# Start the first output-projection chunk (x load, bias add, attention transpose and copy) inside the attention block, with the work-buffer pieces rearranged

A Trainium2 kernel in raw Bass, reviewed for correctness before it was run.

## The reference

~~~python
import numpy as np
import jax
import jax.numpy as jnp
def _softmax(x, axis=-1):
    return jax.nn.softmax(x, axis=axis)
def _gelu(x):
    return jax.nn.gelu(x, approximate=True)
def _silu(x):
    return jax.nn.silu(x)
def _sigmoid(x):
    return jax.nn.sigmoid(x)
def _layernorm(x, axis=-1, eps=1e-05):
    m = jnp.mean(x, axis=axis, keepdims=True)
    v = jnp.var(x, axis=axis, keepdims=True)
    return (x - m) / jnp.sqrt(v + eps)
def _scatter_add(tgt, idx, src, axis=0):
    return tgt.at[idx].add(src)
def _segment_sum(src, seg, n):
    return jax.ops.segment_sum(src, seg, n)
kernel_name = 'mk_seq_postln_d1_jaxref_r8_ae1b4d'
def setup_inputs(seed: int=0):
    np.random.seed(seed)
    _w = jnp.asarray
    def _L0_attn_setup():
        import jax, jax.numpy as jnp
        import numpy as np
        D_MODEL = 256
        H = 16
        D_K = D_MODEL // H
        key = jax.random.key(seed)
        ks = jax.random.split(key, 9)
        b, n, d = (2, 256, D_MODEL)
        s = 1.0 / np.sqrt(d)
        return {'x': jax.random.normal(ks[0], (b, n, d), jnp.float32), 'Wq': jax.random.normal(ks[1], (d, d), jnp.float32) * s, 'bq': jax.random.normal(ks[2], (d,), jnp.float32) * 0.01, 'Wk': jax.random.normal(ks[3], (d, d), jnp.float32) * s, 'bk': jax.random.normal(ks[4], (d,), jnp.float32) * 0.01, 'Wv': jax.random.normal(ks[5], (d, d), jnp.float32) * s, 'bv': jax.random.normal(ks[6], (d,), jnp.float32) * 0.01, 'Wo': jax.random.normal(ks[7], (d, d), jnp.float32) * s, 'bo': jax.random.normal(ks[8], (d,), jnp.float32) * 0.01}
    _L0_attn_in = _L0_attn_setup()
    def _L0_ffn_setup():
        import jax, jax.numpy as jnp
        import numpy as np
        B, S, H = (1, 128, 256)
        F = 128
        E = 16
        K = 2
        NS = 1
        ROUTE_SCALE = 1.0
        key = jax.random.key(seed)
        ks = jax.random.split(key, 8)
        def w(k, shape, fan_in):
            return jax.random.normal(k, shape, jnp.float32) * fan_in ** (-0.5)
        return {'hidden_states': jax.random.normal(ks[0], (B, S, H), jnp.float32), 'gate_w': w(ks[1], (H, E), H), 'expert_bias': jnp.zeros((E,), jnp.float32), 'shared_gate_w': w(ks[2], (H, F * NS), H), 'shared_up_w': w(ks[3], (H, F * NS), H), 'shared_down_w': w(ks[4], (F * NS, H), F * NS), 'experts_gate_up': w(ks[5], (E, H, 2 * F), H), 'experts_down': w(ks[6], (E, F, H), F)}
    _L0_ffn_in = _L0_ffn_setup()
    _d = {'L0_attn_x': _L0_attn_in['x'], 'L0_attn_Wq': _L0_attn_in['Wq'], 'L0_attn_bq': _L0_attn_in['bq'], 'L0_attn_Wk': _L0_attn_in['Wk'], 'L0_attn_bk': _L0_attn_in['bk'], 'L0_attn_Wv': _L0_attn_in['Wv'], 'L0_attn_bv': _L0_attn_in['bv'], 'L0_attn_Wo': _L0_attn_in['Wo'], 'L0_attn_bo': _L0_attn_in['bo'], 'L0_ffn_gate_w': _L0_ffn_in['gate_w'], 'L0_ffn_expert_bias': _L0_ffn_in['expert_bias'], 'L0_ffn_shared_gate_w': _L0_ffn_in['shared_gate_w'], 'L0_ffn_shared_up_w': _L0_ffn_in['shared_up_w'], 'L0_ffn_shared_down_w': _L0_ffn_in['shared_down_w'], 'L0_ffn_experts_gate_up': _L0_ffn_in['experts_gate_up'], 'L0_ffn_experts_down': _L0_ffn_in['experts_down']}
    _x0 = _d['L0_attn_x']
    _d['L0_attn_x'] = jax.random.normal(jax.random.fold_in(jax.random.key(seed), 1), (4, 1024, 256), dtype=_x0.dtype)
    del _x0
    return _d
def reference(L0_attn_x, L0_attn_Wq, L0_attn_bq, L0_attn_Wk, L0_attn_bk, L0_attn_Wv, L0_attn_bv, L0_attn_Wo, L0_attn_bo, L0_ffn_gate_w, L0_ffn_expert_bias, L0_ffn_shared_gate_w, L0_ffn_shared_up_w, L0_ffn_shared_down_w, L0_ffn_experts_gate_up, L0_ffn_experts_down):
    def _L0_attn_ref(x, Wq, bq, Wk, bk, Wv, bv, Wo, bo):
        import jax, jax.numpy as jnp
        import numpy as np
        D_MODEL = 256
        H = 16
        D_K = D_MODEL // H
        b, n, d = x.shape
        h, dk = (H, D_K)
        def split_heads(t):
            return t.reshape(b, n, h, dk).transpose(0, 2, 1, 3)
        q = split_heads(x @ Wq + bq)
        k = split_heads(x @ Wk + bk)
        v = split_heads(x @ Wv + bv)
        scores = jnp.einsum('bhqd,bhkd->bhqk', q, k) / jnp.sqrt(jnp.float32(dk))
        causal = jnp.tril(jnp.ones((n, n), dtype=bool))
        scores = jnp.where(causal[None, None], scores, -jnp.inf)
        attn = jax.nn.softmax(scores, axis=-1)
        out = jnp.einsum('bhqk,bhkd->bhqd', attn, v)
        out = out.transpose(0, 2, 1, 3).reshape(b, n, d)
        return out @ Wo + bo
    def _L0_ffn_ref(hidden_states, gate_w, expert_bias, shared_gate_w, shared_up_w, shared_down_w, experts_gate_up, experts_down):
        import jax, jax.numpy as jnp
        import numpy as np
        B, S, H = (1, 128, 256)
        F = 128
        E = 16
        K = 2
        NS = 1
        ROUTE_SCALE = 1.0
        b, s, h = hidden_states.shape
        x = hidden_states.reshape(-1, h)
        T = x.shape[0]
        router_logits = (x @ gate_w).astype(jnp.float32)
        scores = jax.nn.sigmoid(router_logits)
        _, selected = jax.lax.top_k(scores + expert_bias[None, :], K)
        top_scores = jnp.take_along_axis(scores, selected, axis=1)
        top_scores = top_scores / (top_scores.sum(-1, keepdims=True) + 1e-20)
        top_scores = top_scores * ROUTE_SCALE
        shared = jax.nn.silu(x @ shared_gate_w) * (x @ shared_up_w) @ shared_down_w
        comb = jnp.zeros((T, E), jnp.float32).at[jnp.arange(T)[:, None], selected].add(top_scores)
        routed = jnp.zeros_like(x)
        for e in range(E):
            gu = x @ experts_gate_up[e]
            g, u = jnp.split(gu, 2, axis=-1)
            routed = routed + comb[:, e:e + 1] * (jax.nn.silu(g) * u @ experts_down[e])
        return (shared + routed).reshape(b, s, h)
    x = L0_attn_x
    x = _layernorm(x + _L0_attn_ref(x, L0_attn_Wq, L0_attn_bq, L0_attn_Wk, L0_attn_bk, L0_attn_Wv, L0_attn_bv, L0_attn_Wo, L0_attn_bo), axis=-1)
    x = _layernorm(x + _L0_ffn_ref(x, L0_ffn_gate_w, L0_ffn_expert_bias, L0_ffn_shared_gate_w, L0_ffn_shared_up_w, L0_ffn_shared_down_w, L0_ffn_experts_gate_up, L0_ffn_experts_down), axis=-1)
    return x
_drawn_inputs = setup_inputs
def setup_inputs(seed=0):
    import zlib
    import numpy as np
    out = dict(_drawn_inputs(seed))
    spreads = {'L0_ffn_expert_bias': (0.0, 0.1)}
    factors = {'L0_attn_bq': 8.0, 'L0_attn_bk': 8.0}
    for name, (base, spread) in spreads.items():
        noise = np.random.default_rng([zlib.crc32(name.encode()), seed]).standard_normal(out[name].shape)
        drawn = base * np.exp(spread * noise) if base else spread * noise
        out[name] = jnp.asarray(drawn.astype(out[name].dtype))
    for name, factor in factors.items():
        out[name] = (out[name] * factor).astype(out[name].dtype)
    return out
~~~

## The kernel before

This version passed the check below.

Parts that the change does not touch are left out, as marked.

~~~python
from contextlib import ExitStack
import numpy as np
import concourse.bass as bass
from concourse import mybir
F32 = mybir.dt.float32
BF16 = mybir.dt.bfloat16
I32 = mybir.dt.int32
U32 = mybir.dt.uint32
ALU = mybir.AluOpType
ACT = mybir.ActivationFunctionType
AX = mybir.AxisListType
CONSTANTS = 7
P = 128
B, N, D = 4, 1024, 256
H, DK = 16, 16
DC = D // P
GH = 4
GROUPS = H // GH
GW = GH * DK
STEPS = B * GROUPS
CH = 512
HALVES = N // CH
CT = CH // P
NT = N // P
TILES = B * NT
E, F, TOPK = 16, 128, 2
EPS = 1e-5
NEG = -1e30
PRODUCTS = [(0, 0), (0, 1), (1, 0), (0, 2), (2, 0), (1, 1)]
KS = len(PRODUCTS) * DK
KM = KS + 3
UNITS = [(qc, kt) for qc in range(HALVES) for kt in range(CT * (qc + 1))]
NU = len(UNITS)
DIAG = [u for u, (qc, kt) in enumerate(UNITS) if kt >= CT * qc]
PSLOTS = 3
MAXES = []
# ... lines 37 to 41 left out
NM = len(MAXES)
NM0 = sum(m[0] < CT for m in MAXES)
STACKS = 3
RING = [4, 5, 7]
# ... lines 46 to 48 left out
STEP = """
# ... lines 50 to 61 left out
TURN_AFTER = 3
ORDER = attention_order()
RING_USERS = [item for item in ORDER if item[0] in ("max", "turn_max", "turn_out")]
# ... lines 65 to 83 left out
EARLY = [("max", n) for n in range(NM)]
EARLY.insert(NM0 + TURN_AFTER, ("turn_max", 0))
EARLY_BANKS = [6, 7]
EARLY_CHUNKS = 3
# ... lines 88 to 93 left out
CHUNKS = B * HALVES
SPLIT = (5, 3)
SECTIONS = len(SPLIT)
SEC_TILES = [CT * c for c in SPLIT]
SEC_BLOCKS = [t * TOPK + E for t in SEC_TILES]
SEC_PAIRS = [n // 2 for n in SEC_BLOCKS]
CHUNK_AT, TILE_AT, BLOCK_AT, PAIR_AT = [[sum(of[:g]) for g in range(SECTIONS + 1)]
                                        for of in (SPLIT, SEC_TILES, SEC_BLOCKS, SEC_PAIRS)]
MOST_TILES, MOST_BLOCKS = max(SEC_TILES), max(SEC_BLOCKS)
PAIRS = PAIR_AT[SECTIONS]
ROW = D + 4
TRASH = TOPK * TILES * P
TRASHES = 12
ZSLOTS = 8
ZS = 6
# ... lines 109 to 118 left out
FILLS = fills()
# ... lines 120 to 149 left out
def build(nc, x, xT, Wq, bq, Wk, bk, Wv, bv, Wo, bo, gate_w, expert_bias, sg_w, su_w, sd_w, gu_w, down_w, out):
    with ExitStack() as ctx:
        def sb(name, shape, dt):
            return ctx.enter_context(nc.sbuf_tensor(name, shape, dt))
        def sem(name):
            return ctx.enter_context(nc.semaphore(name))
        def dram(name, shape, dt):
            return nc.dram_tensor(name, shape, dt, kind="Internal").ap()
# ... lines 158 to 160 left out
        ps = ctx.enter_context(nc.psum_tensor("ps", [P, 8, CH], F32))
# ... lines 162 to 192 left out
        work = sb("work", [P, 8208], F32)
        def piece(at, *dims):
            n = int(np.prod(dims))
            v = work[:, at:at + n]
# ... lines 197 to 215 left out
        MASK_AT = GH * N + TRASHES * ROW
# ... lines 217 to 220 left out
        stack_loaded = [sem(f"stack_loaded{r}") for r in range(STACKS)]
        def load_stacks(sp, i, r, low=0, high=len(PRODUCTS)):
            for n, (qp, kp) in list(enumerate(PRODUCTS))[low:high]:
                for s, (dst, part) in enumerate(((qs, qp), (ks, kp))):
# ... lines 225 to 228 left out
        vg = [held.enter_context(nc.sbuf_tensor(f"vg{r}", [P, NT, GH, 32], F32)) for r in range(2)]
        vg.append(work[:, 6144:7168].rearrange("p (t h e) -> p t h e", t=NT, h=GH))
        oT = [held.enter_context(nc.sbuf_tensor(f"oT{r}", [P, CH], F32)) for r in range(2)]
        mT = [held.enter_context(nc.sbuf_tensor(f"mT{r}", [3 * GH, CH], BF16)) for r in range(2)]
        recip = held.enter_context(nc.sbuf_tensor("recip", [P, CT, GH], F32))
        m_neg = held.enter_context(nc.sbuf_tensor("m_neg", [P, NT, GH], F32))
        m_neg_late = held.enter_context(nc.sbuf_tensor("m_neg_late", [P, CT, GH], F32))
        m_rest = held.enter_context(nc.sbuf_tensor("m_rest", [P, NT, GH], F32))
        m_parts = held.enter_context(nc.sbuf_tensor("m_parts", [P, NT, 3, GH], BF16))
# ... lines 238 to 265 left out
        def piece_maximum(dve, i, n, bank):
            qt, h, heads, half, w = MAXES[n]
            dst = m_neg[:, qt, h:h + heads] if half == 0 else m_neg_late[:, qt - CT, h:h + heads]
            if masked_by_vector(n):
                scores = ps[:, bank, 0:w]
                wait_apart(dve, score_max_ready, NM * i + n + 1, dve_waited)
                dve.tensor_tensor_reduce(out=scores, in0=scores, in1=wide_mask[:, CH - w:], scale=-1.0, scalar=-NEG,
                                         op0=ALU.add, op1=ALU.min, accum_out=dst).then_inc(reduced, 1)
                return
            dve.wait_ge(score_max_ready, NM * i + n + 1)
# ... lines 276 to 296 left out
            dve.tensor_copy(m_parts[:, tiles, 1, :], m_rest[:, tiles, :]).then_inc(m_step, 1)
            dve.wait_ge(m_step, done + 3)
            dve.tensor_tensor(m_parts[:, tiles, 2, :], m_rest[:, tiles, :], m_parts[:, tiles, 1, :],
                              ALU.subtract).then_inc(m_ready[qc], 1)
        def load_max(sp, i, r, qc):
            sp.wait_ge(mT_copied[qc], i + 1)
            for part in range(3):
                sp.dma_start(qs[r][KS + part:KS + part + 1, :, qc * CH:(qc + 1) * CH],
                             mT[qc][part * GH:(part + 1) * GH, :]).then_inc(m_loaded[qc], 16)
        with ExitStack() as c1:
            xt = [piece(at, DC, CH) for at in (0, 1024, 7168)]
            rest = [piece(2048 + 512 * t, CH) for t in range(4)]
            parts = [piece(4096 + 768 * t, 768).bitcast(BF16).rearrange("p (r t) -> p r t", r=3) for t in range(4)]
            xt_loaded = [sem(f"xt_loaded{i}") for i in range(3)]
            proj_ready = [sem(f"proj_ready{t}") for t in range(4)]
            hi_ready = sem("hi_ready")
            rest_ready = [sem(f"rest_ready{t}") for t in range(4)]
            mid_ready = sem("mid_ready")
            lo_ready = sem("lo_ready")
            stored = [sem(f"stored{t}") for t in range(4)]
            v_ready = [sem(f"v_ready{i}") for i in range(2)]
            v_copied = [sem(f"v_copied{i}") for i in range(2)]
            big_loaded = sem("big_loaded")
            xT_v = xT.rearrange("(c p) t -> p c t", p=P)
            blank = wgu[:, :, :, :].rearrange("p e c n -> p (e c n)")[:, GH * N:GH * N + TRASHES * ROW] \
                .rearrange("p (b d) -> p b d", d=ROW)
            blank_ready = sem("blank_ready")
            def project_sync(sp):
# ... lines 325 to 327 left out
                def store(c, stack):
                    b, half = divmod(c, HALVES)
                    if stack is not None:
                        for t in range(4):
                            sp.wait_ge(stored[t], 16 * HALVES)
                    for t in range(4):
                        sp.wait_ge(lo_ready, c * 4 + t + 1)
# ... lines 335 to 347 left out
            def project_gpsimd(pool):
                pool.memset(ident[:, :], 0.0).then_inc(const_zeroed, 1)
                pool.memset(ident_b[:, :], 0.0).then_inc(const_zeroed, 1)
                pool.memset(mask_b[:, :], 0.0).then_inc(const_zeroed, 1)
# ... lines 352 to 374 left out
                pool.iota(iota_blk[:, :], [[1, MOST_BLOCKS]], base=0, channel_multiplier=0,
                          allow_small_or_imprecise_dtypes=True).then_inc(const_ready, 1)
                def low(c, b, half):
                    for t in range(4):
                        pool.wait_ge(mid_ready, c * 4 + t + 1)
# ... lines 380 to 382 left out
                for i in range(2):
                    pool.wait_ge(v_copied[i], HALVES)
                values(pool, 0, 0)
                staggered(pool, [(0, low)], CHUNKS, turns=(4, CHUNKS))
            def project_scalar(act):
# ... lines 388 to 391 left out
                act.dma_start(bv_all[:, :], bv.partition_broadcast(P)).then_inc(bv_loaded, 16)
                act.dma_start(bo_all[:, :], bo.partition_broadcast(P)).then_inc(big_loaded, 16)
                act.dma_start(ebias[:, :], expert_bias.partition_broadcast(P)).then_inc(big_loaded, 16)
                act.dma_start(wo[:, :, :], Wo.rearrange("(c p) n -> p c n", p=P)).then_inc(big_loaded, 16)
                act.dma_start(gate[:, :, :], gate_w.rearrange("(c p) n -> p c n", p=P)).then_inc(big_loaded, 16)
                act.dma_start(wsg[:, :, :], sg_w.rearrange("(c p) n -> p c n", p=P)).then_inc(big_loaded, 16)
                act.dma_start(wsu[:, :, :], su_w.rearrange("(c p) n -> p c n", p=P)).then_inc(big_loaded, 16)
                act.dma_start(wsd[:, :], sd_w).then_inc(big_loaded, 16)
                act.dma_start(wdn[:, :, :], down_w.rearrange("e p n -> p e n")).then_inc(big_loaded, 16)
                act.wait_ge(bqk_loaded, 32)
                def high(c, t):
# ... lines 403 to 406 left out
                def middle(c, t):
                    act.wait_ge(rest_ready[t], c + 1)
                    act.activation(parts[t][:, 1, :], rest[t], ACT.Copy).then_inc(mid_ready, 1)
                def split(c, b, half):
                    high(c, 0)
                    for t in range(1, 4):
# ... lines 413 to 416 left out
            def project_vector(dve):
# ... lines 418 to 421 left out
                def early(c, g):
                    for k in early_share(c, g):
# ... lines 424 to 430 left out
                        else:
                            copy_maxima(dve, 0, 0, EARLY_BANKS[k % 2])
                def take(c, b, half):
                    for t in range(4):
                        if isinstance(c, int):
# ... lines 436 to 452 left out
            def project_tensor(pe):
                def early(c, g):
                    for k in early_share(c, g):
# ... lines 456 to 464 left out
                        else:
                            turn_maxima(pe, 0, 0, EARLY_BANKS[k % 2])
                def project(c, b, half):
                    pe.wait_ge(xt_loaded[c % 3], 16 * (c // 3) + 16)
                    for t in range(4):
# ... lines 470 to 496 left out
            SCORE_BANK, OUT_BANK = 0, 6
# ... lines 498 to 508 left out
            def _(sp):
# ... lines 510 to 520 left out
                sp.wait_ge(blank_ready, 2)
                for i in range(1, 14):
                    step(i, i % STACKS)
                    if i <= len(FILLS):
                        g, n, at, size = FILLS[i - 1]
                        sp.dma_start(y_sorted[g][n * P:(n + size) * P, :]
                                     .rearrange("(b p) d -> p b d", p=P), blank[:, at:at + size, :]).then_inc(blank_stored, 16)
                step(14, 14 % STACKS, load=False)
                step(15, 15 % STACKS, more=False)
                sp.wait_ge(blank_stored, 16 * len(FILLS))
            @blk.gpsimd
            def _(pool):
                project_gpsimd(pool)
                def mask(i, u):
                    off = P * (UNITS[u][1] - CT * UNITS[u][0])
                    s = (u % PSLOTS) * GH
                    wait_apart(pool, exp_done, 2 * (NU * i + u) + 2, pool_waited)
                    blk_ = probs[:, s:s + GH, off:off + P]
                    pool.affine_select(out=blk_, in_=blk_, compare_op=ALU.is_ge, fill=0.0, base=0,
# ... lines 540 to 553 left out
                clear_third()
                for i in range(1, STACKS + 1):
                    step(i, i % STACKS)
                with pool.Fori(1, 4) as j:
                    for q in range(STACKS):
                        step(STACKS * j + q + 1, (q + 1) % STACKS)
                step(13, 13 % STACKS)
                step(14, 14 % STACKS)
                step(15, 15 % STACKS, more=False)
            @blk.scalar
            def _(act):
                project_scalar(act)
                def exp(i, u):
                    off = CH - unit_width(u)
                    s = (u % PSLOTS) * GH
                    if isinstance(i, int) and i == 0 and u == 1:
                        act.wait_ge(lo_ready, 4 * CHUNKS)
                    if isinstance(i, int) and i == 0 and u == 2:
                        for t in range(4):
# ... lines 573 to 579 left out
                def copy_out(i, qc):
                    act.wait_ge(pv_done, NU * i + (CT if qc == 0 else NU))
                    wait_count(act, oT_ready, 2 * i + qc - 1)
                    act.activation(oT[qc][:, :], ps[:, OUT_BANK, :], ACT.Copy).then_inc(o_copied, 1)
                def step(i, prev=True):
                    for u in range(NU):
                        exp(i, u)
                        if u == 1 and prev:
                            copy_out(i - 1, 1)
                        if u == CT + 1:
                            copy_out(i, 0)
                step(0, prev=False)
                step(1)
                with act.Fori(2, STEPS) as i:
                    step(i)
                copy_out(STEPS - 1, 1)
                act.wait_ge(big_loaded, 16 * 8)
            @blk.vector
            def _(dve):
                project_vector(dve)
                def normalise(i, qc):
                    o = ps[:, ring_bank(("turn_out", qc, 0)), :].rearrange("p (t h e) -> p t h e", t=CT, e=32)
                    dve.wait_ge(oT_ready, 2 * i + qc + 1)
                    wait_count(dve, a_written, 2 * i + qc)
                    dve.reciprocal(recip[:, :, :], o[:, :, :, DK]).then_inc(recip_ready, 1)
                    dve.wait_ge(recip_ready, 2 * i + qc + 1)
                    dve.tensor_tensor(a_all[:, qc * CT:(qc + 1) * CT, bass.ds(i, 1), :]
                                      .rearrange("p t a (h e) -> p (t a) h e", e=DK), o[:, :, :, 0:DK],
                                      recip[:, :, :].unsqueeze(3).broadcast_to((P, CT, GH, DK)), ALU.mult)\
                        .then_inc(a_written, 1)
                def step(i, first=False, last=False):
                    max_parts(dve, i, 1)
# ... lines 612 to 629 left out
            def _(pe):
# ... lines 631 to 641 left out
                def weigh(i, r, u):
# ... lines 643 to 645 left out
                    if u in DIAG:
                        pe.wait_ge(masked, len(DIAG) * i + DIAG.index(u) + 1)
                    else:
                        pe.wait_ge(exp_done, 2 * (NU * i + u) + 2)
# ... lines 650 to 655 left out
                def ring_free(i, item, first, last, second=False):
# ... lines 657 to 664 left out
                    else:
                        wait_count(pe, a_written, 2 * (i - ago) + (1 if n == 0 else 0))
                def turn_out(i, qc):
                    pe.wait_ge(o_copied, 2 * i + qc + 1)
# ... lines 669 to 696 left out
                            else:
                                turn_out(i - n, n)
                step(0, 0, 0, first=True)
                step(1, 0, 1, second=True)
                pe.wait_ge(ones_ready, 2 * STACKS)
                for i in range(2, STEPS - 1):
                    step(i, i // STACKS, i % STACKS)
                step(15, 5, 15 % STACKS, last=True)
                weigh(STEPS - 1, 15 % STACKS, NU - 1)
                pe.wait_ge(a_written, 2 * STEPS - 1)
                turn_out(STEPS - 1, 1)
        held.close()
        scores_all = sb("scores_all", [P, TILES, E], F32)
        chosen = sb("chosen", [P, TOPK, TILES], F32)
        weight = sb("weight", [P, TOPK, TILES], F32)
        row_of = sb("row_of", [P, TOPK, TILES], U32)
        block_expert = sb("block_expert", [P, BLOCK_AT[SECTIONS]], U32)
        with ExitStack() as c3:
            def small(name, shape, dt=F32):
                return c3.enter_context(nc.sbuf_tensor(name, shape, dt))
            attnT = [piece(2048 + 1024 * r, DC, CH) for r in range(2)]
            xr = [piece(at, CT, D) for at in (0, 1024, 4096, 5120)]
            res = [piece(6144 + 1024 * r, CT, D) for r in range(2)]
            stats = small("stats", [P, CT, 6])
            moments = [small(f"moments{r}", [P, CT, 2]) for r in range(2)]
            rstd = [small(f"rstd{r}", [P, CT]) for r in range(2)]
            shift = [moments[r][:, :, 0] for r in range(2)]
            enl = small("enl", [P, CT, E])
            biased = small("biased", [P, CT, E])
            top = small("top", [P, CT, 8])
            top_at = small("top_at", [P, CT, 8], U32)
            gact = [wqk[:, r, :, :].rearrange("p c n -> p (c n)") for r in range(2)]
            TE = MOST_TILES * E
            def by_tile(words, at, g):
                return words[:, at:at + SEC_TILES[g] * E].rearrange("p (t e) -> p t e", e=E)
            picks = small("picks", [P, TOPK * TE])
            pick = [[by_tile(picks, TE * j, g) for j in range(TOPK)] for g in range(SECTIONS)]
# ... lines 734 to 748 left out
            gx = [piece(2064 + 256 * r, 2, F) for r in range(2)]
            hx = [piece(2576 + 256 * r, 2, F) for r in range(2)]
            hxT = [piece(3088 + 256 * r, 2, P) for r in range(2)]
            home = small("home", [P, 2 * PAIRS], U32)
            zg = [piece(3600 + 512 * r, TOPK, D) for r in range(ZSLOTS)]
            acc_all = stacks[:, :, :, :, :].rearrange("p a b c d -> p (a b c d)").bitcast(F32) \
                .rearrange("p (t d) -> p t d", d=D)
            acc = [acc_all[:, c * CT:(c + 1) * CT, :] for c in range(CHUNKS)]
            zs = [y_all[:, 2 * r:2 * r + 2, :] for r in range(ZS)]
            assert 2 * ZS <= SEC_TILES[0]
            moments2 = [small(f"second_moments{r}", [P, CT, 2]) for r in range(CHUNKS)]
            stats2 = small("second_stats", [P, CT, 6])
            rstd2 = [small(f"second_rstd{r}", [P, CT]) for r in range(CHUNKS)]
            shift2 = [moments2[c][:, :, 0] for c in range(CHUNKS)]
            wgu_loaded = sem("wgu_loaded")
            x_loaded = [sem(f"x_loaded{r}") for r in range(len(xr))]
            xb_ready = sem("xb_ready")
            aT_ready = sem("aT_ready")
            aT_copied = sem("aT_copied")
            wo_ready = sem("wo_ready")
            res_ready = sem("res_ready")
            stats_ready = sem("stats_ready")
            moments_ready = sem("moments_ready")
            rstd_step = sem("rstd_step")
            rstd_ready = sem("rstd_ready")
            y_saved = sem("y_saved")
            yT_ready = sem("yT_ready")
            yT_copied = sem("yT_copied")
            logit_ready = sem("logit_ready")
# ... lines 778 to 806 left out
            gathered = [sem(f"gathered{r}") for r in range(ZSLOTS)]
            first_added = sem("first_added")
            both_added = sem("both_added")
            stats2_ready = sem("stats2_ready")
            moments2_ready = sem("moments2_ready")
            rstd2_step = sem("rstd2_step")
            rstd2_ready = sem("rstd2_ready")
            normed = sem("normed")
            out_stored = [sem(f"out_stored{c}") for c in range(CHUNKS)]
            x_v = x.rearrange("b (t p) d -> p (b t) d", p=P)
            o_v = out.rearrange("b (t p) d -> p (b t) d", p=P)
            RS = 4 + 2 * CT
            y_rows = [y_sorted[g].rearrange("(n p) d -> p n d", p=P) for g in range(SECTIONS)]
            z_tiles = z_back[0:TRASH, :].rearrange("(j t p) d -> p t j d", j=TOPK, p=P)
            LAST_FROM = PAIR_AT[1] + 6
            SENT_BEFORE = 16
            COUNT_BANK = 7
            PARTS = [(c, 0, CT) for c in range(CHUNKS - 1)] + [(CHUNKS - 1, 0, CT // 2), (CHUNKS - 1, CT // 2, CT)]
            blk = c3.enter_context(nc.Block())
            @blk.sync
            def _(sp):
                for c in range(CHUNKS):
                    r = c % len(xr)
                    wait_count(sp, res_ready, c - len(xr) + 1)
                    sp.dma_start(xr[r], x_v[:, c * CT:(c + 1) * CT, :]).then_inc(x_loaded[r], 16)
                sp.dma_start(wgu[:, :, :, :].rearrange("p e c n -> p (e c) n"),
                             gu_w.rearrange("e (c p) n -> p (e c) n", p=P)).then_inc(wgu_loaded, 16)
                def load_z(u):
                    wait_count(sp, both_added, u - ZSLOTS + 1)
                    sp.dma_start(zg[u % ZSLOTS], z_tiles[:, u]).then_inc(gathered[u % ZSLOTS], 16)
                def z_complete(g):
                    for r in range(ZS):
                        sp.wait_ge(z_stored[r], 32 * len(range(r, PAIR_AT[g + 1], ZS)))
                def beside_rows(n):
                    if n == LAST_FROM:
# ... lines 842 to 859 left out
                    load_z(u)
                for c, low, high in PARTS[-2:]:
                    sp.wait_ge(normed, CT * c + high)
                    sp.dma_start(o_v[:, c * CT + low:c * CT + high, :], acc[c][:, low:high, :])\
                        .then_inc(out_stored[c], 16)
                for c in range(CHUNKS):
                    sp.wait_ge(out_stored[c], 16 * sum(part[0] == c for part in PARTS))
            @blk.gpsimd
            def _(pool):
                def add_bias(c):
                    r = c % len(xr)
                    pool.wait_ge(x_loaded[r], 16 * (c // len(xr)) + 16)
                    for t in range(CT):
                        pool.tensor_tensor(xr[r][:, t, :], xr[r][:, t, :], bo_all[:, :], ALU.add).then_inc(xb_ready, 1)
                def deviation(c):
                    r = c % 2
                    pool.wait_ge(moments_ready, CT * c + CT)
                    pool.tensor_scalar(rstd[r][:, :], moments[r][:, :, 1], EPS, None, ALU.add).then_inc(rstd_step, 1)
                    pool.tensor_scalar(shift[r], shift[r], -1.0, None, ALU.mult).then_inc(rstd_step, 1)
                    pool.wait_ge(rstd_step, 3 * c + 2)
                    pool.tensor_tensor(rstd[r][:, :], rstd[r][:, :], minus_half[:, :], ALU.pow).then_inc(rstd_step, 1)
                    pool.wait_ge(rstd_step, 3 * c + 3)
                    pool.tensor_tensor(shift[r], shift[r], rstd[r][:, :], ALU.mult).then_inc(rstd_ready, 1)
# ... lines 883 to 885 left out
                def scatter(g, i):
                    j, t = divmod(i, SEC_TILES[g])
                    q, first = divmod(t, SEC_TILES[g] // 2)
                    t += TILE_AT[g]
# ... lines 890 to 903 left out
                def second_deviation(k):
                    c, low, high = PARTS[k]
                    dev, to = rstd2[c][:, low:high], shift2[c][:, low:high]
                    pool.wait_ge(moments2_ready, CT * c + high)
                    pool.tensor_scalar(dev, moments2[c][:, low:high, 1], EPS, None, ALU.add).then_inc(rstd2_step, 1)
                    pool.tensor_scalar(to, to, -1.0, None, ALU.mult).then_inc(rstd2_step, 1)
                    pool.wait_ge(rstd2_step, 3 * k + 2)
                    pool.tensor_tensor(dev, dev, minus_half[:, low:high], ALU.pow).then_inc(rstd2_step, 1)
                    pool.wait_ge(rstd2_step, 3 * k + 3)
                    pool.tensor_tensor(to, to, dev, ALU.mult).then_inc(rstd2_ready, 1)
                write_ids(0, 0, TILES)
                add_bias(0)
                add_bias(1)
                for c in range(CHUNKS):
                    deviation(c)
                    if c + 2 < CHUNKS:
                        add_bias(c + 2)
                pool.wait_ge(ids_written, 1)
                SCATTERS = [TOPK * t for t in SEC_TILES]
                for g in range(SECTIONS):
                    pool.wait_ge(rows_ready, g + 1)
                    for i in range(SCATTERS[0] if g == 0 else SENT_BEFORE):
                        scatter(g, i)
                for n in range(PAIRS):
                    send_home(n)
                    for i in range(SENT_BEFORE + 2 * n, min(SENT_BEFORE + 2 * n + 2, SCATTERS[1])):
                        scatter(1, i)
                for k in range(len(PARTS)):
                    second_deviation(k)
            @blk.scalar
            def _(act):
                def copy_attn(c):
                    act.wait_ge(aT_ready, c + 1)
                    wait_count(act, wo_ready, 2 * c - 2)
                    act.activation(attnT[c % 2], ps[:, 0:2, :], ACT.Copy).then_inc(aT_copied, 1)
                def norm(c):
                    r = c % 2
                    act.wait_ge(rstd_ready, c + 1)
                    for t in range(CT):
                        act.activation(y_all[:, c * CT + t, :], res[r][:, t, :], ACT.Identity,
                                       scale=rstd[r][:, t:t + 1], bias=shift[r][:, t:t + 1]).then_inc(y_saved, 1)
                def copy_y(c):
                    act.wait_ge(yT_ready, c + 1)
                    act.activation(yT_all[:, :, c * CH:(c + 1) * CH], ps[:, 4:6, :], ACT.Copy).then_inc(yT_copied, 1)
                def exp(c):
                    act.wait_ge(logit_ready, c + 1)
# ... lines 950 to 956 left out
                def turned(n, k2, r):
                    act.wait_ge(ysT_ready, n + 1)
                    wait_count(act, gu_ready, n - 1)
                    act.activation(ysT[r].rearrange("p h k t -> p (h k t)"), ps[:, r, :], ACT.Copy)\
                        .then_inc(ysT_copied, 1)
                def silu(n, k2, r):
                    act.wait_ge(gu_ready, n + 1)
                    wait_count(act, hx_ready, n - 1)
                    act.activation(gx[r], ps[:, 2 + r, :].rearrange("p (k c) -> p k c", k=2)[:, :, 0:F], ACT.Silu)\
                        .then_inc(gx_ready, 1)
                def result(n, k2, r):
                    act.wait_ge(z_ready, n + 1)
                    wait_count(act, z_stored[n % ZS], 32 * (n // ZS))
                    act.activation(zs[n % ZS], ps[:, 6 + r, :].rearrange("p (k d) -> p k d", k=2), ACT.Copy)\
                        .then_inc(z_copied, 1)
                copy_attn(0)
                for t in range(CHUNKS):
                    if t + 1 < CHUNKS:
                        copy_attn(t + 1)
                    if t >= 2:
                        exp(t - 2)
                    if t >= 1:
                        copy_y(t - 1)
                    norm(t)
                gate(0, 0, 0)
                exp(CHUNKS - 2)
                copy_y(CHUNKS - 1)
                gate(1, 0, 1)
# ... lines 985 to 1000 left out
            def _(dve):
                def residual(c):
                    r = c % 2
                    wait_count(dve, y_saved, CT * (c - 1))
                    for i in range(2):
                        dve.wait_ge(xb_ready, CT * c + 2 * i + 2)
                        dve.wait_ge(wo_ready, 2 * c + i + 1)
                        ins = dve.tensor_tensor(res[r][:, 2 * i:2 * i + 2, :],
                                                ps[:, 2 + i, :].rearrange("p (t d) -> p t d", d=D),
# ... lines 1010 to 1012 left out
                    for t in range(CT):
                        dve.bn_stats(stats[:, t, :], res[r][:, t, :]).then_inc(stats_ready, 1)
                    dve.wait_ge(stats_ready, CT * c + CT)
                    for t in range(CT):
                        dve.bn_aggr(moments[r][:, t, :], stats[:, t, :]).then_inc(moments_ready, 1)
                def route(c):
                    tiles = bass.ds(c * CT, CT)
                    dve.wait_ge(enl_ready, c + 1)
                    dve.tensor_scalar(biased[:, :, :], enl[:, :, :], 1.0, None, ALU.add).then_inc(route_step, 1)
                    dve.wait_ge(route_step, RS * c + 1)
                    dve.reciprocal(scores_all[:, tiles, :], biased[:, :, :]).then_inc(route_step, 1)
# ... lines 1024 to 1043 left out
                def pick_experts(g):
                    dve.wait_ge(route_step, RS * CHUNK_AT[g + 1])
                    T = SEC_TILES[g]
# ... lines 1047 to 1050 left out
                    link(dve.memset(pick_b[:, T:T + 1, :], 0.0))
                    dve.tensor_tensor(pick_b[:, 0:T, :], pick[g][0], pick[g][1], ALU.add).then_inc(picked, 1)
                def weights(g):
                    prod, top_g, sum_g = run[g][0], top_s[g], sum_s[g]
# ... lines 1055 to 1101 left out
                def shared_add(c):
                    for i in range(2):
# ... lines 1104 to 1106 left out
                        dve.tensor_tensor(sh_all[:, tiles, :], y_all[:, tiles, :],
                                          ps[:, 2 + i, :].rearrange("p (t d) -> p t d", d=D),
                                          ALU.add).then_inc(shared_done, 1)
                def take_home(n, k2, r):
                    dve.wait_ge(ys_loaded[r], 16 * k2 + 16)
# ... lines 1112 to 1122 left out
                def combine(u):
# ... lines 1124 to 1126 left out
                    dve.scalar_tensor_tensor(a[:, t, :], z[:, 0, :], weight[:, 0, u:u + 1], sh_all[:, u, :],
                                             ALU.mult, ALU.add).then_inc(first_added, 1)
                    dve.wait_ge(first_added, u + 1)
                    dve.scalar_tensor_tensor(a[:, t, :], z[:, 1, :], weight[:, 1, u:u + 1], a[:, t, :],
                                             ALU.mult, ALU.add).then_inc(both_added, 1)
                    dve.wait_ge(both_added, u + 1)
                    dve.bn_stats(stats2[:, t, :], a[:, t, :]).then_inc(stats2_ready, 1)
# ... lines 1134 to 1170 left out
                shared_add(6)
                block_experts(1, ends)
                shared_add(7)
                staggered(dve, [(0, take_home), (1, hidden), (2, hidden_turned)], PAIRS, until=LAST_FROM // 2 * 2,
                          beside=last_stage)
                for u in range(min(PAIRS + 2 - LAST_FROM, TILE_AT[1]), TILES):
                    combine(u)
            @blk.tensor
            def _(pe):
                def turn_attn(c):
                    b, half = divmod(c, HALVES)
                    wait_count(pe, aT_copied, c)
                    for h in range(DC):
                        groups = slice(b * GROUPS + h * GROUPS // DC, b * GROUPS + (h + 1) * GROUPS // DC)
                        for t in range(CT):
                            mm = pe.transpose(ps[:, h, t * P:(t + 1) * P],
                                              a_all[:, half * CT + t, groups, :].rearrange("p g e -> p (g e)"),
                                              ident[:, :])
                    mm.then_inc(aT_ready, 1)
                def project(c):
                    pe.wait_ge(aT_copied, c + 1)
                    wait_count(pe, res_ready, c)
                    for i in range(2):
                        for t in (2 * i, 2 * i + 1):
                            for h in range(DC):
                                mm = pe.matmul(ps[:, 2 + i, (t % 2) * D:(t % 2 + 1) * D],
                                               attnT[c % 2][:, h, t * P:(t + 1) * P], wo[:, h, :],
                                               start=(h == 0), stop=(h == DC - 1))
                        mm.then_inc(wo_ready, 1)
                def turn_y(c):
                    pe.wait_ge(y_saved, CT * (c + 1))
# ... lines 1202 to 1264 left out
                def turn_hidden(n, k2, r):
                    pe.wait_ge(hx_ready, n + 1)
                    wait_count(pe, hxT_copied, n - 1)
                    for k in range(2):
                        mm = pe.transpose(ps[:, 4 + r, k * P:(k + 1) * P], hx[r][:, k, :], ident[:, :])
                    mm.then_inc(hxT_ready, 1)
                def down(n, k2, r):
                    pe.wait_ge(hxT_copied, n + 1)
                    wait_count(pe, z_copied, n - 1)
                    for k in range(2):
                        e = picks["down"][k]
                        mm = pe.matmul(ps[:, 6 + r, D * k:D * (k + 1)], hxT[r][:, k, :],
                                       wdn[:, bass.ds(e, 1), :].squeeze(1), start=True, stop=True)
                    mm.then_inc(z_ready, 1)
                def shared_turns(low, high):
                    staggered(pe, [(0, shared_gate_up), (1, shared_down)], CHUNKS, turns=(low, high))
                turn_attn(0)
                for t in range(CHUNKS + 1):
                    if t < CHUNKS:
                        project(t)
                    if t == CHUNK_AT[1] + 2:
                        count_picks(0)
                    if t == CHUNKS:
                        break
                    if t + 1 < CHUNKS:
                        turn_attn(t + 1)
                    if t >= 2:
                        logits(t - 2)
                    if t >= 1:
                        turn_y(t - 1)
                shared_gate_up(0, 0, 0)
                logits(CHUNKS - 2)
                turn_y(CHUNKS - 1)
                pe.wait_ge(yT_copied, CHUNKS)
                shared_gate_up(1, 0, 1)
# ... lines 1300 to 1316 left out
_INS = ["x", "xT", "Wq", "bq", "Wk", "bk", "Wv", "bv", "Wo", "bo", "gate_w", "expert_bias", "sg_w", "su_w", "sd_w",
        "gu_w", "down_w"]
def kernel(**inputs):
# ... lines 1320 to 1333 left out
    for name in _INS:
        a = _np.ascontiguousarray(given[name])
        arrays[f"in_{name}"] = a
        args.append(nc.dram_tensor(f"in_{name}", a.shape, _mybir.dt.from_np(a.dtype), kind="ExternalInput").ap())
    args.append(nc.dram_tensor("out_0", (B, N, D), _mybir.dt.float32, kind="ExternalOutput").ap())
# ... lines 1339 to 1342 left out
~~~

## The change

The change fills the seam between the attention block and the block that follows it. While the last attention step drains, SP loads the first chunk of `x`, GpSimd adds `bo` to it, TensorE transposes chunk 0 of `a_all`, and ScalarE copies the result into `attnT[0]`. `xr[0]` moves to offset 7168 of `work` so that it can be filled during attention, and `res[1]` takes the vacated offset 0. The helpers and their semaphores move ahead of both blocks, and the later loops start from chunk 1.

~~~diff
--- before.py
+++ after.py
@@ -302,8 +302,35 @@
             sp.wait_ge(mT_copied[qc], i + 1)
             for part in range(3):
                 sp.dma_start(qs[r][KS + part:KS + part + 1, :, qc * CH:(qc + 1) * CH],
                              mT[qc][part * GH:(part + 1) * GH, :]).then_inc(m_loaded[qc], 16)
+        attnT = [piece(2048 + 1024 * r, DC, CH) for r in range(2)]
+        xr = [piece(at, CT, D) for at in (7168, 1024, 4096, 5120)]
+        x_loaded = [sem(f"x_loaded{r}") for r in range(len(xr))]
+        xb_ready = sem("xb_ready")
+        aT_ready = sem("aT_ready")
+        aT_copied = sem("aT_copied")
+        wo_ready = sem("wo_ready")
+        x_v = x.rearrange("b (t p) d -> p (b t) d", p=P)
+        def add_bias(pool, c):
+            r = c % len(xr)
+            pool.wait_ge(x_loaded[r], 16 * (c // len(xr)) + 16)
+            for t in range(CT):
+                pool.tensor_tensor(xr[r][:, t, :], xr[r][:, t, :], bo_all[:, :], ALU.add).then_inc(xb_ready, 1)
+        def copy_attn(act, c):
+            act.wait_ge(aT_ready, c + 1)
+            wait_count(act, wo_ready, 2 * c - 2)
+            act.activation(attnT[c % 2], ps[:, 0:2, :], ACT.Copy).then_inc(aT_copied, 1)
+        def turn_attn(pe, c):
+            b, half = divmod(c, HALVES)
+            wait_count(pe, aT_copied, c)
+            for h in range(DC):
+                groups = slice(b * GROUPS + h * GROUPS // DC, b * GROUPS + (h + 1) * GROUPS // DC)
+                for t in range(CT):
+                    mm = pe.transpose(ps[:, h, t * P:(t + 1) * P],
+                                      a_all[:, half * CT + t, groups, :].rearrange("p g e -> p (g e)"),
+                                      ident[:, :])
+            mm.then_inc(aT_ready, 1)
         with ExitStack() as c1:
             xt = [piece(at, DC, CH) for at in (0, 1024, 7168)]
             rest = [piece(2048 + 512 * t, CH) for t in range(4)]
             parts = [piece(4096 + 768 * t, 768).bitcast(BF16).rearrange("p (r t) -> p r t", r=3) for t in range(4)]
@@ -526,8 +553,9 @@
                         sp.dma_start(y_sorted[g][n * P:(n + size) * P, :]
                                      .rearrange("(b p) d -> p b d", p=P), blank[:, at:at + size, :]).then_inc(blank_stored, 16)
                 step(14, 14 % STACKS, load=False)
                 step(15, 15 % STACKS, more=False)
+                sp.dma_start(xr[0], x_v[:, 0:CT, :]).then_inc(x_loaded[0], 16)
                 sp.wait_ge(blank_stored, 16 * len(FILLS))
             @blk.gpsimd
             def _(pool):
                 project_gpsimd(pool)
@@ -559,8 +587,10 @@
                         step(STACKS * j + q + 1, (q + 1) % STACKS)
                 step(13, 13 % STACKS)
                 step(14, 14 % STACKS)
                 step(15, 15 % STACKS, more=False)
+                pool.wait_ge(big_loaded, 16 * 8)
+                add_bias(pool, 0)
             @blk.scalar
             def _(act):
                 project_scalar(act)
                 def exp(i, u):
@@ -592,8 +622,9 @@
                 step(1)
                 with act.Fori(2, STEPS) as i:
                     step(i)
                 copy_out(STEPS - 1, 1)
+                copy_attn(act, 0)
                 act.wait_ge(big_loaded, 16 * 8)
             @blk.vector
             def _(dve):
                 project_vector(dve)
@@ -702,8 +733,10 @@
                 for i in range(2, STEPS - 1):
                     step(i, i // STACKS, i % STACKS)
                 step(15, 5, 15 % STACKS, last=True)
                 weigh(STEPS - 1, 15 % STACKS, NU - 1)
+                pe.wait_ge(a_written, 2 * GROUPS)
+                turn_attn(pe, 0)
                 pe.wait_ge(a_written, 2 * STEPS - 1)
                 turn_out(STEPS - 1, 1)
         held.close()
         scores_all = sb("scores_all", [P, TILES, E], F32)
@@ -713,11 +746,9 @@
         block_expert = sb("block_expert", [P, BLOCK_AT[SECTIONS]], U32)
         with ExitStack() as c3:
             def small(name, shape, dt=F32):
                 return c3.enter_context(nc.sbuf_tensor(name, shape, dt))
-            attnT = [piece(2048 + 1024 * r, DC, CH) for r in range(2)]
-            xr = [piece(at, CT, D) for at in (0, 1024, 4096, 5120)]
-            res = [piece(6144 + 1024 * r, CT, D) for r in range(2)]
+            res = [piece(at, CT, D) for at in (6144, 0)]
             stats = small("stats", [P, CT, 6])
             moments = [small(f"moments{r}", [P, CT, 2]) for r in range(2)]
             rstd = [small(f"rstd{r}", [P, CT]) for r in range(2)]
             shift = [moments[r][:, :, 0] for r in range(2)]
@@ -760,13 +791,8 @@
             stats2 = small("second_stats", [P, CT, 6])
             rstd2 = [small(f"second_rstd{r}", [P, CT]) for r in range(CHUNKS)]
             shift2 = [moments2[c][:, :, 0] for c in range(CHUNKS)]
             wgu_loaded = sem("wgu_loaded")
-            x_loaded = [sem(f"x_loaded{r}") for r in range(len(xr))]
-            xb_ready = sem("xb_ready")
-            aT_ready = sem("aT_ready")
-            aT_copied = sem("aT_copied")
-            wo_ready = sem("wo_ready")
             res_ready = sem("res_ready")
             stats_ready = sem("stats_ready")
             moments_ready = sem("moments_ready")
             rstd_step = sem("rstd_step")
@@ -812,9 +838,8 @@
             rstd2_step = sem("rstd2_step")
             rstd2_ready = sem("rstd2_ready")
             normed = sem("normed")
             out_stored = [sem(f"out_stored{c}") for c in range(CHUNKS)]
-            x_v = x.rearrange("b (t p) d -> p (b t) d", p=P)
             o_v = out.rearrange("b (t p) d -> p (b t) d", p=P)
             RS = 4 + 2 * CT
             y_rows = [y_sorted[g].rearrange("(n p) d -> p n d", p=P) for g in range(SECTIONS)]
             z_tiles = z_back[0:TRASH, :].rearrange("(j t p) d -> p t j d", j=TOPK, p=P)
@@ -824,9 +849,9 @@
             PARTS = [(c, 0, CT) for c in range(CHUNKS - 1)] + [(CHUNKS - 1, 0, CT // 2), (CHUNKS - 1, CT // 2, CT)]
             blk = c3.enter_context(nc.Block())
             @blk.sync
             def _(sp):
-                for c in range(CHUNKS):
+                for c in range(1, CHUNKS):
                     r = c % len(xr)
                     wait_count(sp, res_ready, c - len(xr) + 1)
                     sp.dma_start(xr[r], x_v[:, c * CT:(c + 1) * CT, :]).then_inc(x_loaded[r], 16)
                 sp.dma_start(wgu[:, :, :, :].rearrange("p e c n -> p (e c) n"),
@@ -865,13 +890,8 @@
                 for c in range(CHUNKS):
                     sp.wait_ge(out_stored[c], 16 * sum(part[0] == c for part in PARTS))
             @blk.gpsimd
             def _(pool):
-                def add_bias(c):
-                    r = c % len(xr)
-                    pool.wait_ge(x_loaded[r], 16 * (c // len(xr)) + 16)
-                    for t in range(CT):
-                        pool.tensor_tensor(xr[r][:, t, :], xr[r][:, t, :], bo_all[:, :], ALU.add).then_inc(xb_ready, 1)
                 def deviation(c):
                     r = c % 2
                     pool.wait_ge(moments_ready, CT * c + CT)
                     pool.tensor_scalar(rstd[r][:, :], moments[r][:, :, 1], EPS, None, ALU.add).then_inc(rstd_step, 1)
@@ -911,14 +931,13 @@
                     pool.tensor_tensor(dev, dev, minus_half[:, low:high], ALU.pow).then_inc(rstd2_step, 1)
                     pool.wait_ge(rstd2_step, 3 * k + 3)
                     pool.tensor_tensor(to, to, dev, ALU.mult).then_inc(rstd2_ready, 1)
                 write_ids(0, 0, TILES)
-                add_bias(0)
-                add_bias(1)
+                add_bias(pool, 1)
                 for c in range(CHUNKS):
                     deviation(c)
                     if c + 2 < CHUNKS:
-                        add_bias(c + 2)
+                        add_bias(pool, c + 2)
                 pool.wait_ge(ids_written, 1)
                 SCATTERS = [TOPK * t for t in SEC_TILES]
                 for g in range(SECTIONS):
                     pool.wait_ge(rows_ready, g + 1)
@@ -931,12 +950,8 @@
                 for k in range(len(PARTS)):
                     second_deviation(k)
             @blk.scalar
             def _(act):
-                def copy_attn(c):
-                    act.wait_ge(aT_ready, c + 1)
-                    wait_count(act, wo_ready, 2 * c - 2)
-                    act.activation(attnT[c % 2], ps[:, 0:2, :], ACT.Copy).then_inc(aT_copied, 1)
                 def norm(c):
                     r = c % 2
                     act.wait_ge(rstd_ready, c + 1)
                     for t in range(CT):
@@ -968,12 +983,11 @@
                     act.wait_ge(z_ready, n + 1)
                     wait_count(act, z_stored[n % ZS], 32 * (n // ZS))
                     act.activation(zs[n % ZS], ps[:, 6 + r, :].rearrange("p (k d) -> p k d", k=2), ACT.Copy)\
                         .then_inc(z_copied, 1)
-                copy_attn(0)
                 for t in range(CHUNKS):
                     if t + 1 < CHUNKS:
-                        copy_attn(t + 1)
+                        copy_attn(act, t + 1)
                     if t >= 2:
                         exp(t - 2)
                     if t >= 1:
                         copy_y(t - 1)
@@ -1176,18 +1190,8 @@
                 for u in range(min(PAIRS + 2 - LAST_FROM, TILE_AT[1]), TILES):
                     combine(u)
             @blk.tensor
             def _(pe):
-                def turn_attn(c):
-                    b, half = divmod(c, HALVES)
-                    wait_count(pe, aT_copied, c)
-                    for h in range(DC):
-                        groups = slice(b * GROUPS + h * GROUPS // DC, b * GROUPS + (h + 1) * GROUPS // DC)
-                        for t in range(CT):
-                            mm = pe.transpose(ps[:, h, t * P:(t + 1) * P],
-                                              a_all[:, half * CT + t, groups, :].rearrange("p g e -> p (g e)"),
-                                              ident[:, :])
-                    mm.then_inc(aT_ready, 1)
                 def project(c):
                     pe.wait_ge(aT_copied, c + 1)
                     wait_count(pe, res_ready, c)
                     for i in range(2):
@@ -1277,18 +1281,17 @@
                                        wdn[:, bass.ds(e, 1), :].squeeze(1), start=True, stop=True)
                     mm.then_inc(z_ready, 1)
                 def shared_turns(low, high):
                     staggered(pe, [(0, shared_gate_up), (1, shared_down)], CHUNKS, turns=(low, high))
-                turn_attn(0)
                 for t in range(CHUNKS + 1):
                     if t < CHUNKS:
                         project(t)
                     if t == CHUNK_AT[1] + 2:
                         count_picks(0)
                     if t == CHUNKS:
                         break
                     if t + 1 < CHUNKS:
-                        turn_attn(t + 1)
+                        turn_attn(pe, t + 1)
                     if t >= 2:
                         logits(t - 2)
                     if t >= 1:
                         turn_y(t - 1)
~~~

## The check

The check is the build for the chip, then a run in the instruction-level simulator with its race detector on. The run must end, and the outputs must be finite and agree with the reference within bounds. The ways it can end:

A. it passes
B. a data race: two accesses to the same memory (SBUF, PSUM or DRAM) that nothing orders, a PSUM bank conflict among them
C. a semaphore race: a wait that different increments can meet, or an increment or clear that is not ordered with a wait and can change what the wait sees
D. deadlock or hang: instructions wait on each other for ever, whether the build finds the cycle, the simulator stops, or the run times out
E. NaN or inf turns up in an output or on the way
F. wrong values: finite, but they differ from the reference by more than the check allows
G. a read of memory that was never written or still holds another tile's data, or an access out of bounds
H. the build refuses the kernel: no space, an operand or instruction that the hardware rules do not allow, or a check of the builder such as low-precision accumulation
I. the chip stops the program with an error

## The review, before the run

**PSUM banks 0 and 1.** `turn_attn(pe, 0)` writes `ps[:, 0]` and `ps[:, 1]`, which attention uses for scores. It follows `weigh(STEPS - 1, ..., NU - 1)`. Unit 11 is diagonal, so that call waits on `masked`, and GpSimd's mask waits for `exp_done` of the same unit. Every exp read is therefore over. The ring is banks 4, 5 and 7, and the output is bank 6. In the next block `turn_attn(pe, 1)` waits for `aT_copied` 1. Safe under the bank rule of the Trainium skill's "PSUM — Partial Sum Buffer".

**`a_all`.** Chunk 0 needs steps 0..3, qc 0. Normalisations run in order and add one each, so `pe.wait_ge(a_written, 2 * GROUPS)` = 8 covers them. Step 15 may still be writing, but to group 15, which is disjoint from groups 0..3.

**`attnT[0]`, words 2048:3072.** Twelve probability rows of 512 appear to occupy 0:6144, so this is slot 1, last used by unit 10. ScalarE has just run `copy_out(STEPS - 1, 1)`, which waits for `pv_done` = 192, so every weigh is complete.

**`xr[0]`, 7168:8192.** This was `xt[2]` in projection. SP issues the load after `step(15)`, long after its stores waited on `lo_ready`. `vg[2]` ends at 7168. GpSimd waits for `x_loaded[0]` at 16. The second load into this piece, c = 4, waits for `res_ready` 1, and `add_bias(pool, 4)` waits for 32.

**`bo_all`.** `pool.wait_ge(big_loaded, 16 * 8)` matches eight DMAs and is the full total.

**Counts and hangs.** `aT_ready`, `aT_copied` and `xb_ready` keep their totals (1 each, and 4, for chunk 0). TensorE posts `aT_ready` before it waits for `a_written` 31. ScalarE runs `copy_out` before it waits for `aT_ready`. GpSimd waits only for `big_loaded` and SP's load. No cycle was found.

**Layout of the next block.** `res[1]` 0:1024, `xr[1]` 1024, `attnT` 2048:4096, `xr[2]` and `xr[3]` 4096:6144, `res[0]` 6144 and `xr[0]` 7168 are disjoint. The question is who overwrites them later. `zg[6]` and `zg[7]` now follow `xr[0]`, whose last read is `residual(4)`. That is safe.

**`res[1]` at 0:1024 deserves the least trust.** `gx` begins at 2064, and two row buffers of 2×260 plus two `ysT` of 512 make exactly 2064. The expert row buffers `ys` therefore very likely occupy 0:1040. SP fills them by DMA once section 0 has been scattered.

Before the change that space held `xr[0]`, last read by VectorE in `residual(4)`. GpSimd's `moments_ready` wait in `deviation(7)` ordered that read before every scatter.

Now ScalarE's `norm(7)` reads `res[1]` there, after `deviation(7)` has posted `rstd_ready`. GpSimd does not wait for `norm(7)`. It goes on to `pool.wait_ge(rows_ready, g + 1)` and the scatters.

Section 0 covers chunks 0..4. `count_picks(0)` runs on TensorE at t = 7, before `logits(5)`. `residual(7)` proves only `y_saved` ≥ 24, which is `norm(5)`. The first later ScalarE event that would prove `norm(7)` is `gate(0, 0, 0)` or `exp(CHUNKS - 2)`.

If VectorE posts `rows_ready` 1 before `route(6)`, which an early section is meant to allow, then nothing orders the ScalarE read of `res[1]` before the SP write of `ys`. Forty scatters make a real collision unlikely, but a detector that follows semaphores would report it. The old home at 7168 was next used by `zg`, ordered through ScalarE's own later results. The omitted lines with VectorE's order and SP's waits could still close this.

**Numerics and build.** The arithmetic, shapes and semaphore total are unchanged. Every visible call has the new signature.

Chances: A 0.43, B 0.48, C 0.02, D 0.02, E 0.01, F 0.02, G 0.01, H 0.01, I 0.00.

Forecast: B

## The result

The version failed with a data race.

~~~text
RaceCondition: Single-core race (core 0)
WRITE(work) without proper synchronization with prior op READ(work) which is Activation instruction #544, but this WRITE is only synchronized with Activation instructions through #536. The current op is SDMA packets on HWDGE queue of SP (qSPDynamicHW) engines 0,1,2,3,4,5,6,7,8,9,10,11,12,13,14,15 (#346 on engine 0).
Prior Instruction I-7619 : ACT Activation wait:S[rstd_ready]>=8 out=[dt.float32@v_home_set+7280:[[8320, 128], [1, 256]]] in=[dt.float32@work_set:[[8208, 128], [1, 256]], dt.float32@moments1_set:[[8, 128], [2, 1]], dt.float32@rstd1_set:[[4, 128], [1, 1]], 0] func=ActivationFunctionType.Identity  update:S[y_saved]++1
Current Instruction I-6582 :  SP DMACopy wait:S[scattered0_1_1]>=160 out=[dt.float32@work_set:[[8208, 128], [260, 2], [1, 260]]] in=[dt.float32@y_sorted0_set:[[260, 128], [33280, 2], [1, 260]]] queue=qSPDynamicHW mode=Copy oob_is_err=True cce_op=AluOpType.bypass single_packet=False ant_dge_precooked=True  update:S[ys_loaded0]+=16
~~~

## The repair

A later version passed the same check. Against the failing version:

~~~diff
--- before.py
+++ after.py
@@ -298,19 +298,19 @@
             dve.wait_ge(m_step, done + 3)
             dve.tensor_tensor(m_parts[:, tiles, 2, :], m_rest[:, tiles, :], m_parts[:, tiles, 1, :],
                               ALU.subtract).then_inc(m_ready[qc], 1)
         def load_max(sp, i, r, qc):
             sp.wait_ge(mT_copied[qc], i + 1)
             for part in range(3):
                 sp.dma_start(qs[r][KS + part:KS + part + 1, :, qc * CH:(qc + 1) * CH],
                              mT[qc][part * GH:(part + 1) * GH, :]).then_inc(m_loaded[qc], 16)
         attnT = [piece(2048 + 1024 * r, DC, CH) for r in range(2)]
-        xr = [piece(at, CT, D) for at in (7168, 1024, 4096, 5120)]
+        xr = [piece(at, CT, D) for at in (7168, 1024, 4096, 0)]
         x_loaded = [sem(f"x_loaded{r}") for r in range(len(xr))]
         xb_ready = sem("xb_ready")
         aT_ready = sem("aT_ready")
         aT_copied = sem("aT_copied")
         wo_ready = sem("wo_ready")
         x_v = x.rearrange("b (t p) d -> p (b t) d", p=P)
         def add_bias(pool, c):
             r = c % len(xr)
             pool.wait_ge(x_loaded[r], 16 * (c // len(xr)) + 16)
@@ -741,19 +741,19 @@
         held.close()
         scores_all = sb("scores_all", [P, TILES, E], F32)
         chosen = sb("chosen", [P, TOPK, TILES], F32)
         weight = sb("weight", [P, TOPK, TILES], F32)
         row_of = sb("row_of", [P, TOPK, TILES], U32)
         block_expert = sb("block_expert", [P, BLOCK_AT[SECTIONS]], U32)
         with ExitStack() as c3:
             def small(name, shape, dt=F32):
                 return c3.enter_context(nc.sbuf_tensor(name, shape, dt))
-            res = [piece(at, CT, D) for at in (6144, 0)]
+            res = [piece(at, CT, D) for at in (6144, 5120)]
             stats = small("stats", [P, CT, 6])
             moments = [small(f"moments{r}", [P, CT, 2]) for r in range(2)]
             rstd = [small(f"rstd{r}", [P, CT]) for r in range(2)]
             shift = [moments[r][:, :, 0] for r in range(2)]
             enl = small("enl", [P, CT, E])
             biased = small("biased", [P, CT, E])
             top = small("top", [P, CT, 8])
             top_at = small("top_at", [P, CT, 8], U32)
             gact = [wqk[:, r, :, :].rearrange("p c n -> p (c n)") for r in range(2)]
~~~

## Which parts matter

Each of these was run through the same check:

- only the part of the repair at lines 307 to 307 (from `xr = [piece(at, CT, D) for at in (7168, 1024, 4096, 5120)]`) of the failing version: failed with a data race ("RaceCondition: Single-core race (core 0) / WRITE(work) without proper synchronization with prior op WRITE(work) that updates x_loaded3 to 16, but this WRITE only waited on x_loaded3 >= 0. The prior op is SDMA packets on HWDGE queue of SP (qSPDynamicHW) engines 0,1,2,3,4,5,6,7,8,9,10,11,12,13,14,15 (#340 on engine 0). / Prior Instruction I-6568 :  SP DMACopy out=[dt.float32@work_set:[[8208, 128], [256, 4], [1, 256]]] in=[dt.float32@in_x_set+393216:[[256, 128], [32768, 4], [1, 256]]] queue=qSPDynamicHW mode=Copy oob_is_err=True cce_op=AluOpType.bypass sing")
- only the part of the repair at lines 750 to 750 (from `res = [piece(at, CT, D) for at in (6144, 0)]`) of the failing version: failed with a data race ("RaceCondition: Single-core race (core 0) / WRITE(work) without proper synchronization with prior op WRITE(work) that updates x_loaded3 to 16, but this WRITE only waited on x_loaded3 >= 0. The prior op is SDMA packets on HWDGE queue of SP (qSPDynamicHW) engines 0,1,2,3,4,5,6,7,8,9,10,11,12,13,14,15 (#340 on engine 0). / Prior Instruction I-6568 :  SP DMACopy out=[dt.float32@work_set+5120:[[8208, 128], [256, 4], [1, 256]]] in=[dt.float32@in_x_set+393216:[[256, 128], [32768, 4], [1, 256]]] queue=qSPDynamicHW mode=Copy oob_is_err=True cce_op=AluOpType.bypass")

## Why

**Fault.** The change moves `xr[0]` to word 7168 of `work` and puts `res` at `(6144, 0)`, so `res[1]` now occupies words 0:1024. The expert row buffers filled through `ys_loaded` also start at word 0. The tool prints such a load with `out=[dt.float32@work_set:[[8208, 128], [260, 2], [1, 260]]]`, which covers words 0:520.

**The two accesses.** The prior read waits on `rstd_ready` ≥ 8, and `norm(c)` waits on `rstd_ready` ≥ c + 1, so c = 7. Its output offset is 7280 = 28 · 260, tile 28 of `y_all`, the first tile of chunk 7. Its input is words 0:256 of `work`, which is `res[1][:, 0, :]`.

The write is an SP load of sorted rows from section 0. It waits for `scattered0_1_1` ≥ 160, ten scatters of 16. That proves those ten scatters are done and says nothing about `norm(7)`.

**Why nothing orders them.** GpSimd's `deviation(7)` posts `rstd_ready` 8 and does not wait for ScalarE to use it. GpSimd goes on to `pool.wait_ge(rows_ready, g + 1)` and the section 0 scatters.

Section 0 is chunks 0 to 4, so its rows need the routing of those chunks only. On the PE side, `count_picks(0)` comes before `logits(5)`. On ScalarE, `norm(7)` stands after `exp(5)` and `copy_y(6)`.

The tool says the write is ordered after Activation instructions only through #536, and the read is #544. Counting back from `norm(7)` gives `copy_y(6)`, `exp(5)`, four of `norm(6)`, `copy_y(5)`, then `exp(4)` as the eighth. This holds if `exp` issues one counted instruction, and its body is left out. `exp(4)` is the last exp of section 0, which fits.

**Why the earlier version passed.** Words 0:1024 then held `xr[0]`, last read by VectorE in `residual(4)`. GpSimd's `moments_ready` waits in `deviation` put that read before every scatter, and so before the `ys` load. The change gave the space to a buffer with another last reader, ScalarE, which no wait on that path covers.

**Repair.** It exchanges two places: `xr[3]` goes to 0 and `res[1]` to 5120.
- The last reader of `xr[3]` is `residual(7)` on VectorE, which `deviation(7)` covers with `moments_ready` 32 before the scatters.
- `res[1]` at 5120:6144 lies under `zg[2]` to `zg[4]` (4624:6160). Those are loaded from `z_back`, whose rows come from ScalarE's `result`, later in its order than `norm(7)`. The lines that place `load_z` after the `z_stored` waits are partly left out, but the repaired version passed.

This is a cure, since it uses an order that already exists and hides nothing from the checker.

**The parts.** Both lines are needed. With only the `xr` line, `xr[3]` and `res[1]` both sit at 0. With only the `res` line, both sit at 5120. Each run failed with a different race, against the load of chunk 3 (393216 = 3 · 512 · 256). The later write is not printed; `residual(1)` into `res[1]` would fit.

The work moved into the attention block (`turn_attn`, `copy_attn`, `add_bias` and the first `x` load) is unchanged in the passing version and has no part in the fault.

**Not settled.** The lines that define `ys`, post `rows_ready` and hold SP's waits are left out. The dependence of `rows_ready` is inferred from the tool's frontier.

## On a chip

It could do harm on a chip. The Trainium skill's "Trainium Architecture — The Big Picture" says that engines run in parallel, synchronise only through semaphores, and that unsynchronised access to the same memory is a real hazard; a `ys` load landing before `norm(7)` would feed it expert rows in place of the residual. The forty section 0 scatters in between make that unlikely in ordinary timing, but the detector found no wait that forbids it, and no chip run is shown.

## The review in hindsight

The forecast was right, and the place given least trust was the one that failed. The deciding step was to ask who overwrites `res[1]` at 0:1024 later and which engine reads it last: "Now ScalarE's `norm(7)` reads `res[1]` there, after `deviation(7)` has posted `rstd_ready`. GpSimd does not wait for `norm(7)`."

The definition of `ys` is left out, yet its place was worked out from `gx` starting at 2064 = 2·520 + 2·512. The tool confirmed a load of two 260-word rows at word 0.

The check that `residual(7)` proves only `y_saved` ≥ 24 closed one visible path by which VectorE might have carried ScalarE's progress as far as `norm(7)`; the other, `route(6)` waiting for the `exp` that follows `norm(7)`, depends on whether `rows_ready` 1 is posted after it. The remaining condition, that `rows_ready` 1 is posted without waiting for later ScalarE work, rested on omitted lines and was stated as a condition. The tool's frontier of #536 against #544 bears it out. No real flaw is found in the argument.

## What to carry to other kernels

When a change exchanges places inside a shared scratch tensor, list for each place its last reader and the next writer, and recheck the wait that joined them. A place that was safe because VectorE read it last can become a race when ScalarE reads it last, although no wait was edited. Check the later tenants of the space as well as the buffers alive beside it. If the cure is to exchange two places, both lines must move together, as the two partial runs here showed.
